# A change to a kernel

A Trainium2 kernel in raw Bass. Each change is traced through the code before it is run; then its result is given, and at the end why.

## The inputs

From the reference program:

~~~python
kernel_name = 'mk_decoder_preln_d1_seqx_r4_6c532a'
~~~

The reference program's inputs, by name, type and shape:

~~~text
x: float32 [16, 128, 512]
ctx_2048: float32 [16, 128, 512]
L0_attn_w_qkv: float32 [512, 1536]
L0_attn_w_proj: float32 [512, 512]
L0_xattn_w: float32 [512]
L0_xattn_u: float32 [512]
L0_ffn_Wg: float32 [8, 512]
L0_ffn_W1: float32 [8, 352, 512]
L0_ffn_W2: float32 [8, 352, 512]
L0_ffn_W3: float32 [8, 512, 352]
~~~

## The kernel

This version passes the check below. Parts that the changes do not touch are left out, as marked.

~~~python
from contextlib import ExitStack
import concourse.bass as bass
from concourse import mybir
F32 = mybir.dt.float32
F32R = mybir.dt.float32r
U32 = mybir.dt.uint32
I32 = mybir.dt.int32
ALU = mybir.AluOpType
ACT = mybir.ActivationFunctionType
AX_X = mybir.AxisListType.X
P = 128
D = 512
KD = D // P
H = 16
HD = D // H
HB = P // HD
NEG = -1e38
EPS = 1e-5
E = 8
FH = 352
KF = 3
W12 = KD * 2 * FH
WE = W12 + KF * D
NS = 40
WQ = WE // 4
SCALE = float(HD) ** -0.5
CONSTS = [("ident", P), ("cos", HD), ("sin", HD), ("iota", P), ("tri", P), ("ones", P), ("mask", P),
          ("thr", 15), ("tok", 32), ("spare", 1)]
def wait_prev(eng, sem, n):
    if isinstance(n, int) and n <= 0:
        return
    eng.wait_ge(sem, n)
def decoder(nc, x, ctxT, w_qkv, w_proj, wkv_wu, wgT, w_moe, consts, x3_dram, out):
    B = x.shape[0] // P
    with ExitStack() as ctx:
        def sb(name, shape, dt=F32):
            return ctx.enter_context(nc.sbuf_tensor(name, shape, dt))
        def ps(name, shape):
            return ctx.enter_context(nc.psum_tensor(name, shape, F32))
        def sem(name):
            return ctx.enter_context(nc.semaphore(name))
        t0 = ps("t0", [P, D])
        vp = ps("vp", [P, D])
        qk_ps = ps("qk_ps", [P, 2, D])
        tp = ps("tp", [P, 2, D])
# ... lines 46 to 53 left out
        wexp = wbig[:].rearrange("p (b s n) -> p b s n", b=2, s=2)
        wraw = sb("wraw", [P, WE])
# ... lines 56 to 88 left out
        o_sb = sb("o_sb", [P, D])
# ... lines 90 to 94 left out
        kn = sb("kn", [P, D])
        kT = sb("kT", [P, D])
# ... lines 97 to 121 left out
        names = """const_in w_tab_in wg_in stats1 mean1 lnv1 rstd1_ok xn_ok xnT_ps xhi xlo q_ps k_ps v_ps
        rope_a rope_b rope_c qk_ok ropeq_read ropek_read v_ok qT_ps kT_ps qT_ok kb_ok zero_ok s_ps
        mx_ok nb_ok exp_ok pt_ps pt_ok pv_ps rinv_ok o_ok oT_ps ohi olo proj_ps x1_ok st2 mv2_ok
        ln2 rs2 kn_ok knT_ps kT_ok vT_in ev_ok tab_ok om_ok kk_ok dm_ok rla rlb ea_ok ez_ok p_ok q_ok ap_ok
        nd_ok lnd rd_ok y_ok yT_ps x2_ok st3 mv3_ok ln3 rs3 x3_ok x3_out ones_ok wsplit_act wsplit_dve
        out_done wlo_ok whi_ok x2_out spare_out x3T_ps x3T_ok sc_ps sc_ok top_ok oh_ok
        ds_ok e12_ok rk_ps sl_ok sel_ok inv_ps tab_set step m_idg m_xg m_xT m_xhi m_xlo m_gu m_silu m_h m_hT
        m_hhi m_hlo m_y m_yok m_sc held held_x held_y""".split()
# ... lines 130 to 136 left out
        def schedule(eng, body):
            for i in range(5):
                body(i, True, i >= 1, i >= 2, i >= 3, i >= 4)
            with eng.Fori(5, B) as i:
                body(i, True, True, True, True, True)
            for i in range(B, B + 4):
                body(i, False, i < B + 1, i < B + 2, i < B + 3, True)
        def slots(eng, body):
            n = eng.value_load(nslot[0:1, 0:1], min_val=E - 3, max_val=NS - 4) + 3
            for k in range(3):
                body(k, True, k >= 1, k >= 2)
            with eng.Fori(3, n) as k:
                body(k, True, True, True)
            body(n, False, True, True)
            body(n + 1, False, False, True)
        def split_next(eng, k, rest):
            code = eng.value_load(tab[0:1, 1, bass.ds(k - 2, 1)], min_val=8, max_val=8 * E + 7)
            for half in range(2):
                with eng.If((code >> half) & 1 == 1):
                    other = (code >> 2) & 1
                    nxt = code >> 3
                    if not rest and half == 0:
                        wait_prev(eng, s["m_y"], k - 2)
                    if not rest:
                        eng.wait_ge(wraw_in[half], 16 * nxt + 16)
                    for q in (2 * half, 2 * half + 1):
                        a = q * WQ
                        hi = wexp[:, bass.ds(other, 1), 0, a:a + WQ].rearrange("p o n -> p (o n)")
                        lo = wexp[:, bass.ds(other, 1), 1, a:a + WQ].rearrange("p o n -> p (o n)")
                        if rest:
                            eng.wait_ge(s["whi_ok"], 4 * nxt + q + 1)
                            nc.vector.tensor_tensor(lo, wraw[:, a:a + WQ], hi.bitcast(F32), ALU.subtract).then_inc(s["wlo_ok"], 1)
                        else:
                            nc.scalar.activation(hi, wraw[:, a:a + WQ], ACT.Copy).then_inc(s["whi_ok"], 1)
        sel_p = wexp[:, 1].rearrange("p s n -> p (s n)")[:, 0:2 * B * P].rearrange("p (a n) -> p a n", n=P)
        sel_v = wexp[:, 1].rearrange("p s n -> p (s n)")[:, 2 * B * P:2 * B * (P + 3 * NS)].rearrange(
            "p (a v n) -> p a v n", v=3, n=NS)
        pos = [0]
        def tmp(*shape):
            n = 1
            for d in shape:
                n *= d
            a = scratch[:, pos[0]:pos[0] + n]
            pos[0] += n
            if len(shape) == 1:
                return a
            names = "abcd"[:len(shape)]
            return a.rearrange(f"p ({' '.join(names)}) -> p {' '.join(names)}", **dict(zip(names, shape)))
# ... lines 185 to 191 left out
        def _(pool):
            def rotate(i, A, Bs, U, C, Ds):
                e = i - 4
                if Ds:
                    pool.wait_ge(s["rd_ok"], e + 1)
                    wait_prev(pool, s["yT_ps"], e)
                    nc.gpsimd.tensor_tensor(yT[:], apq[:, 0, :], rden[:], ALU.mult).then_inc(s["y_ok"], 1)
                if A:
                    for w, read in enumerate(("ropeq_read", "ropek_read")):
                        pool.wait_ge(s["rope_a"], 2 * i + w + 1)
                        pool.wait_ge(s[read], 2 * i + 2)
                        nc.gpsimd.tensor_tensor(qk[:, w, :], qk[:, w, :], rot[:, w, :], ALU.add).then_inc(s["qk_ok"], 1)
# ... lines 204 to 210 left out
            def gather():
                nc.gpsimd.indirect_dma_start(xn[:], None, x3_dram, bass.IndirectOffsetOnAxis(ap=idg[:], axis=0)).then_inc(s["m_xg"], 16)
            pool.wait_ge(s["m_idg"], 1)
            gather()
            def carry(c, sem):
                nc.gpsimd.tensor_tensor(holdp[:, c:c + 1], holdp[:, 2:3], holdp[:, 2:3], ALU.add).then_inc(sem, 1)
            def scatter(j):
                wait_prev(pool, s["held_y"], j)
                pool.wait_ge(s["m_yok"], j + 1)
                carry(1, s["held_y"])
                nc.gpsimd.indirect_dma_start(out, bass.IndirectOffsetOnAxis(ap=ids_out[:], axis=0), o_sb[:], None,
                                             compute_op=ALU.add).then_inc(s["m_sc"], 16)
            def moe(k, X, M1, M2):
                if X:
                    wait_prev(pool, s["held_x"], k)
                    pool.wait_ge(s["m_idg"], k + 2)
                    pool.wait_ge(s["m_xT"], k + 1)
                    carry(0, s["held_x"])
                    gather()
                if M2 and not (isinstance(k, int) and k < 3):
                    scatter(k - 3)
            slots(pool, moe)
# ... lines 233 to 237 left out
        def _(sp):
            sp.dma_start(cst[:], consts).then_inc(s["const_in"], 16)
            xv = x.rearrange("(b t) d -> t b d", t=P)
            sp.dma_start(xres[:, 0:1, :], xv[:, 0:1, :]).then_inc(x_in[0], 16)
            for k in range(KD):
                sp.dma_start(wqkv_raw[:, k, :], w_qkv[k * P:(k + 1) * P, :]).then_inc(wq_in[k], 16)
            sp.dma_start(wproj_raw, w_proj.rearrange("(k p) n -> p k n", p=P)).then_inc(wp_in, 16)
            sp.dma_start(wg_sb[:], wgT).then_inc(s["wg_in"], 16)
            sp.dma_start(wu_in[:], wkv_wu).then_inc(s["w_tab_in"], 16)
            for g, (a, b) in enumerate(groups[1:]):
                sp.dma_start(xres[:, a:b, :], xv[:, a:b, :]).then_inc(x_in[g + 1], 16)
            sp.wait_ge(s["zero_ok"], 1)
            sp.dma_start(x3_dram[B * P:B * P + P, :], o_sb[:]).then_inc(s["spare_out"], 16)
            sp.dma_start(out[B * P:B * P + P, :], o_sb[:]).then_inc(s["spare_out"], 16)
            def load_expert(e):
                for half in range(2):
                    if e > 0:
                        sp.wait_ge(s["wlo_ok"], 4 * (e - 1) + 2 * half + 2)
                    a = 2 * half * WQ
                    sp.dma_start(wraw[:, a:a + 2 * WQ], w_moe[e][:, a:a + 2 * WQ]).then_inc(wraw_in[half], 16)
            def body(i, A, Bs, U, C, Ds):
                if isinstance(i, int) and i == B + 2:
                    load_expert(1)
                if C:
                    c = i - 3
                    wait_prev(sp, s["ev_ok"], c)
                    sp.dma_start(vT[:].rearrange("p (k t) -> p k t", k=KD), ctxT[bass.ds(c, 1)].rearrange("o p k t -> p (o k) t")).then_inc(s["vT_in"], 16)
                if isinstance(i, int) and i == B:
                    sp.wait_ge(s["kT_ps"], B)
                    load_expert(0)
                if Ds:
                    e = i - 4
                    sp.wait_ge(s["x2_ok"], e + 1)
                    sp.dma_start(out[bass.ds(e * P, P), :], xres[:, bass.ds(e, 1), :].rearrange("p o n -> p (o n)")).then_inc(s["x2_out"], 16)
                    sp.wait_ge(s["x3_ok"], e + 1)
                    sp.dma_start(x3_dram[bass.ds(e * P, P), :], x3n[:]).then_inc(s["x3_out"], 16)
            schedule(sp, body)
            for e in range(2, E):
                load_expert(e)
            sp.wait_ge(s["x2_out"], 16 * B)
            sp.wait_ge(s["x3_out"], 16 * B)
        @block.tensor
        def _(pe):
            def three(dst, k, hi, lo, w_hi, w_lo, first, last):
                pe.matmul(dst, hi[:, k, :], w_hi, start=first, stop=False)
                pe.matmul(dst, hi[:, k, :], w_lo, start=False, stop=False)
                return pe.matmul(dst, lo[:, k, :], w_hi, start=False, stop=last)
            def turn(dst, src):
                for k in range(KD):
                    mm = pe.transpose(dst[:, k * P:(k + 1) * P], src[:, k * P:(k + 1) * P], idm)
                return mm
            def project(dst, hi, lo, w_hi, w_lo, a):
                for k in range(KD):
                    mm = three(dst, k, hi, lo, w_hi[:, k, a:a + D], w_lo[:, k, a:a + D], k == 0, k == KD - 1)
                return mm
            pe.wait_ge(s["const_in"], 16)
            def body(i, A, Bs, U, C, Ds):
                t, u, c, e = i - 1, i - 2, i - 3, i - 4
                def score(j):
                    pe.matmul(so[:, j % 2, :], qT[:, j, :], kblk[:, j].rearrange("p r n -> p (r n)"),
                              start=True, stop=True).then_inc(s["s_ps"], 1)
                def turn_prob(j):
                    pe.wait_ge(s["exp_ok"], 4 * t + j + 1)
                    for r in range(HB):
                        mm = pe.transpose(tp[:, j % 2, r * P:(r + 1) * P], prob[:, HB * j + r, :], idm)
                    mm.then_inc(s["pt_ps"], 1)
                def pv(j):
                    for r in range(HB):
                        h = HB * j + r
                        a = (h % 8) * (HD + 1)
                        mm = pe.matmul(so[:, h // 8, a:a + HD + 1], probT[:, h, :], vext[:, h, :], start=True, stop=True)
                    mm.then_inc(s["pv_ps"], 1)
                if C:
                    pe.wait_ge(s["kn_ok"], c + 1)
                    if isinstance(i, int) and i <= 4:
                        pe.wait_ge(s["xlo"], i)
                    else:
                        pe.wait_ge(s["sc_ok"], e)
                    turn(t0[:], kn).then_inc(s["knT_ps"], 1)
                if Bs:
                    pe.wait_ge(s["qk_ok"], 2 * t + 2)
                    wait_prev(pe, s["pt_ok"], 4 * t)
                    turn(tp[:, 0, :], qk[:, 0, :]).then_inc(s["qT_ps"], 1)
                    turn(tp[:, 1, :], qk[:, 1, :]).then_inc(s["kT_ps"], 1)
                if Bs:
                    if isinstance(i, int) and i <= 2:
                        wait_prev(pe, s["v_ok"], t)
                    else:
                        pe.wait_ge(s["x1_ok"], i - 2)
                    project(vp[:], xnT_hi, xnT_lo, wqkv_hi, wqkv_lo, 2 * D).then_inc(s["v_ps"], 1)
                if A:
                    pe.wait_ge(s["xn_ok"], i + 1)
                    if C:
                        pe.wait_ge(s["kT_ok"], c + 1)
                    else:
                        wait_prev(pe, s["xlo"], i)
                    turn(t0[:], xn).then_inc(s["xnT_ps"], 1)
                if Bs:
                    pe.wait_ge(s["qT_ok"], t + 1)
                    pe.wait_ge(s["kb_ok"], 4 * t + 4)
                    wait_prev(pe, s["o_ok"], 2 * t)
                    score(0)
                    score(1)
                if U:
                    pe.wait_ge(s["o_ok"], 2 * u + 2)
                    if Bs:
                        pe.wait_ge(s["v_ok"], t + 1)
                    else:
                        pe.wait_ge(s["x1_ok"], u)
                    turn(vp[:], o_sb).then_inc(s["oT_ps"], 1)
                if A:
                    if isinstance(i, int) and i == 0:
                        pe.wait_ge(s["wsplit_dve"], KD)
                        pe.wait_ge(s["wsplit_act"], KD)
                    pe.wait_ge(s["xhi"], i + 1)
                    pe.wait_ge(s["xlo"], i + 1)
                    wait_prev(pe, s["ropeq_read"], 2 * i)
                    project(qk_ps[:, 0, :], xnT_hi, xnT_lo, wqkv_hi, wqkv_lo, 0).then_inc(s["q_ps"], 1)
                if Bs:
                    pe.wait_ge(s["exp_ok"], 4 * t + 1)
                    score(2)
                    turn_prob(0)
                    pe.wait_ge(s["exp_ok"], 4 * t + 2)
                    score(3)
                    turn_prob(1)
                if Ds:
                    pe.wait_ge(s["y_ok"], e + 1)
                    if A:
                        pe.wait_ge(s["xlo"], i + 1)
                    elif C:
                        pe.wait_ge(s["kT_ok"], c + 1)
                    else:
                        pe.wait_ge(s["sc_ok"], e)
                    turn(t0[:], yT).then_inc(s["yT_ps"], 1)
                if U:
                    if isinstance(i, int) and i == 2:
                        pe.wait_ge(s["wsplit_dve"], KD + 1)
                        pe.wait_ge(s["wsplit_act"], KD + 1)
                    pe.wait_ge(s["ohi"], u + 1)
                    pe.wait_ge(s["olo"], u + 1)
                    project(vp[:], oT_hi, oT_lo, wproj_hi, wproj_lo, 0).then_inc(s["proj_ps"], 1)
                if A:
                    wait_prev(pe, s["ropek_read"], 2 * i)
                for k in range(KD):
                    if A:
                        mm = three(qk_ps[:, 1, :], k, xnT_hi, xnT_lo, wqkv_hi[:, k, D:2 * D], wqkv_lo[:, k, D:2 * D],
                                   k == 0, k == KD - 1)
                        if k == KD - 1:
                            mm.then_inc(s["k_ps"], 1)
                    if Bs and k < 2:
                        if k == 0:
                            pe.wait_ge(s["exp_ok"], 4 * t + 3)
                        pe.wait_ge(s["pt_ok"], 4 * t + k + 1)
                        pv(k)
                if Bs:
                    pe.wait_ge(s["pt_ok"], 4 * t + 1)
                    turn_prob(2)
                    pe.wait_ge(s["pt_ok"], 4 * t + 2)
                    turn_prob(3)
                if Ds:
                    pe.wait_ge(s["x3_ok"], e + 1)
                    turn(t0[:], x3n).then_inc(s["x3T_ps"], 1)
                if Bs:
                    pe.wait_ge(s["pt_ok"], 4 * t + 3)
                    pv(2)
                if Ds:
                    if isinstance(i, int) and i == 4:
                        pe.wait_ge(s["wg_in"], 16)
                    pe.wait_ge(s["x3T_ok"], e + 1)
                    for k in range(KD):
                        mm = pe.matmul(t0[:, 0:E], x3T[:, k * P:(k + 1) * P], wg_sb[:, k, :], start=k == 0, stop=k == KD - 1)
                    mm.then_inc(s["sc_ps"], 1)
                if Bs:
                    pe.wait_ge(s["pt_ok"], 4 * t + 4)
                    pv(3)
            schedule(pe, body)
            pe.wait_ge(s["oh_ok"], 3)
            pe.matmul(t0[:, 0:P], at["tri"], picked, start=True, stop=True)
            pe.matmul(t0[:, P:2 * P], at["ones"], picked, start=True, stop=True).then_inc(s["rk_ps"], 1)
            pe.wait_ge(s["sel_ok"], 2)
            for a in range(2 * B):
                mm = pe.matmul(vp[:, 0:3 * NS], sel_p[:, a, :], sel_v[:, a].rearrange("p v n -> p (v n)"),
                               start=a == 0, stop=a == 2 * B - 1)
            mm.then_inc(s["inv_ps"], 1)
            pe.wait_ge(s["tab_set"], 1)
            def moe(k, X, M1, M2):
# ... lines 424 to 428 left out
                if M2:
                    pe.wait_ge(s["m_h"], k - 1)
                    wait_prev(pe, s["m_hlo"], k - 2)
                    for f in range(KF):
                        n = min(P, FH - f * P)
                        mm = pe.transpose(vp[0:n, f * P:(f + 1) * P], hsb[:, f * P:f * P + n], idm)
                    mm.then_inc(s["m_hT"], 1)
                if X:
                    pe.wait_ge(s["m_xg"], 16 * (k + 1))
                    wait_prev(pe, s["m_xlo"], k)
                    turn(t0[:], xn).then_inc(s["m_xT"], 1)
                if M1:
                    pe.wait_ge(s["wlo_ok"], 4 * need)
                    pe.wait_ge(s["m_xlo"], k)
                    wait_prev(pe, s["m_h"], k - 1)
                    for g in range(2):
                        for f in range(KD):
                            a = f * 2 * FH + g * FH
                            w_hi = wexp[:, bass.ds(par1, 1), 0, a:a + FH].rearrange("p o n -> p (o n)")
                            w_lo = wexp[:, bass.ds(par1, 1), 1, a:a + FH].rearrange("p o n -> p (o n)")
                            mm = three(qk_ps[:, g, 0:FH], f, xnT_hi, xnT_lo, w_hi, w_lo, f == 0, f == KD - 1)
                    mm.then_inc(s["m_gu"], 1)
                if M2:
                    pe.wait_ge(s["m_hlo"], k - 1)
                    wait_prev(pe, s["m_yok"], k - 2)
                    for f in range(KF):
                        n = min(P, FH - f * P)
                        a = W12 + f * D
                        w_hi = wexp[0:n, bass.ds(par2, 1), 0, a:a + D].rearrange("p o n -> p (o n)")
                        w_lo = wexp[0:n, bass.ds(par2, 1), 1, a:a + D].rearrange("p o n -> p (o n)")
                        mm = three(tp[:, 0, :], f, oT_hi[0:n], oT_lo[0:n], w_hi, w_lo, f == 0, f == KF - 1)
                    mm.then_inc(s["m_y"], 1)
            slots(pe, moe)
        @block.scalar
        def _(act):
            nc.scalar.preload_act_table_set("natural_log_exp_and_others")
            for k in range(KD):
                act.wait_ge(wq_in[k], 16)
                nc.scalar.activation(wqkv_hi[:, k, :], wqkv_raw[:, k, :], ACT.Copy).then_inc(s["wsplit_act"], 1)
            act.wait_ge(wp_in, 16)
            nc.scalar.activation(wproj_hi, wproj_raw, ACT.Copy).then_inc(s["wsplit_act"], 1)
            for g, (a, b) in enumerate(groups):
                act.wait_ge(s["mean1"], b)
                nc.scalar.activation(ln1[:, a:b], mv1[:, a:b, 1], ACT.Ln, bias=eps_c[:, 0:1]).then_inc(s["lnv1"], 1)
                act.wait_ge(s["lnv1"], g + 1)
                nc.scalar.activation(rstd1[:, a:b], ln1[:, a:b], ACT.Exp, scale=-0.5).then_inc(s["rstd1_ok"], 1)
            def body(i, A, Bs, U, C, Ds):
                t, u, c, e = i - 1, i - 2, i - 3, i - 4
                def exps(j):
                    act.wait_ge(s["nb_ok"], 4 * t + j + 1)
                    wait_prev(act, s["pt_ps"], 4 * t + j - 3 if not isinstance(t, int) or t > 0 else 0)
                    for r in range(HB):
                        h = HB * j + r
                        a = nc.scalar.activation(prob[:, h, :], so[:, j % 2, r * P:(r + 1) * P], ACT.Exp,
                                                 bias=nb[:, h:h + 1], scale=SCALE)
                    a.then_inc(s["exp_ok"], 1)
                def take_prob(j):
                    act.wait_ge(s["pt_ps"], 4 * t + j + 1)
                    wait_prev(act, s["pv_ps"], 4 * t if not isinstance(t, int) or t > 0 else 0)
                    nc.scalar.activation(probT[:, HB * j:HB * j + HB, :].rearrange("p h n -> p (h n)"),
                                         tp[:, j % 2, :], ACT.Copy).then_inc(s["pt_ok"], 1)
                def take_o():
                    act.wait_ge(s["oT_ps"], u + 1)
                    wait_prev(act, s["proj_ps"], u)
                    nc.scalar.activation(oT_hi[:].rearrange("p k n -> p (k n)"), vp[:], ACT.Copy).then_inc(s["ohi"], 1)
                if C:
                    act.wait_ge(s["knT_ps"], c + 1)
                    wait_prev(act, s["kk_ok"], c)
                    nc.scalar.activation(kT[:], t0[:], ACT.Copy).then_inc(s["kT_ok"], 1)
                if U and not Bs:
                    take_o()
                    for q in range(4):
                        if q % 2 == 0:
                            act.wait_ge(wraw_in[q // 2], 16)
                        nc.scalar.activation(wexp[:, 0, 0, q * WQ:(q + 1) * WQ], wraw[:, q * WQ:(q + 1) * WQ],
                                             ACT.Copy).then_inc(s["whi_ok"], 1)
                if Bs:
                    act.wait_ge(s["kT_ps"], t + 1)
                    if isinstance(i, int) and i == 1:
                        act.wait_ge(s["zero_ok"], 1)
                    for r in range(HB):
                        nc.scalar.activation(kblk[HD * r:HD * r + HD, :, r, :],
                                             tp[HD * r:HD * r + HD, 1, :].rearrange("p (k n) -> p k n", k=KD),
                                             ACT.Copy).then_inc(s["kb_ok"], 1)
                if Bs:
                    act.wait_ge(s["v_ps"], t + 1)
                    wait_prev(act, s["pv_ps"], 4 * t)
                    nc.scalar.activation(vext[:, :, 0:HD], vp[:].rearrange("p (h d) -> p h d", h=H),
                                         ACT.Copy).then_inc(s["v_ok"], 1)
                if A:
                    act.wait_ge(s["xnT_ps"], i + 1)
                    wait_prev(act, s["v_ps"], i)
                    nc.scalar.activation(xnT_hi[:].rearrange("p k n -> p (k n)"), t0[:], ACT.Copy).then_inc(s["xhi"], 1)
                if C:
                    act.wait_ge(s["dm_ok"], c + 1)
# ... lines 524 to 527 left out
                if Bs:
                    exps(1)
                if U and Bs:
                    take_o()
                if Bs:
# ... lines 533 to 546 left out
                    act.wait_ge(s["rla"], c + 1)
                    nc.scalar.activation(ea[:], relu[:, 0:2, :], ACT.Exp, scale=-1.0).then_inc(s["ea_ok"], 1)
                if Bs:
                    exps(3)
                if Ds:
                    act.wait_ge(s["mv3_ok"], e + 1)
                    nc.scalar.activation(rstd3[:, 0:1], mv3[:, 1:2], ACT.Ln, bias=eps_c[:, 0:1]).then_inc(s["ln3"], 1)
                    act.wait_ge(s["ln3"], e + 1)
                    nc.scalar.activation(rstd3[:, 1:2], rstd3[:, 0:1], ACT.Exp, scale=-0.5).then_inc(s["rs3"], 1)
                if U:
                    act.wait_ge(s["mv2_ok"], u + 1)
                    nc.scalar.activation(rstd2[:, 0:1], mv2[:, 1:2], ACT.Ln, bias=eps_c[:, 0:1]).then_inc(s["ln2"], 1)
                    act.wait_ge(s["ln2"], u + 1)
                    nc.scalar.activation(rstd2[:, 1:2], rstd2[:, 0:1], ACT.Exp, scale=-0.5).then_inc(s["rs2"], 1)
                if Bs:
                    take_prob(2)
                if Bs:
                    take_prob(3)
                if Ds:
                    act.wait_ge(s["x3T_ps"], e + 1)
                    wait_prev(act, s["sc_ps"], e)
                    if C:
                        act.wait_ge(s["ez_ok"], c + 1)
                    nc.scalar.activation(x3T, t0[:], ACT.Copy).then_inc(s["x3T_ok"], 1)
                if C:
                    act.wait_ge(s["nd_ok"], c + 1)
                    wait_prev(act, s["y_ok"], c)
                    nc.scalar.activation(rden[:], apq[:, 1, :], ACT.Ln).then_inc(s["lnd"], 1)
                    act.wait_ge(s["lnd"], c + 1)
                    nc.scalar.activation(rden[:], rden[:], ACT.Exp, scale=-1.0).then_inc(s["rd_ok"], 1)
            schedule(act, body)
            act.wait_ge(s["ds_ok"], 1)
            nc.scalar.activation(e12, ds12, ACT.Exp).then_inc(s["e12_ok"], 1)
            act.wait_ge(s["tab_set"], 1)
            def moe(k, X, M1, M2):
                if M2:
                    act.wait_ge(s["m_hT"], k - 1)
                    wait_prev(act, s["m_y"], k - 2)
                    nc.scalar.activation(oT_hi[:, 0:KF, :].rearrange("p k n -> p (k n)"), vp[:, 0:KF * P],
                                         ACT.Copy).then_inc(s["m_hhi"], 1)
                    split_next(act, k, False)
                if M1:
# ... lines 589 to 591 left out
                if X:
                    act.wait_ge(s["m_xT"], k + 1)
                    wait_prev(act, s["m_gu"], k)
                    nc.scalar.activation(xnT_hi[:].rearrange("p k n -> p (k n)"), t0[:], ACT.Copy).then_inc(s["m_xhi"], 1)
            slots(act, moe)
        @block.vector
        def _(dve):
            v = nc.vector
            v.memset(eps_c[:], EPS)
            for tile in (kblk, omax, pq, o_sb):
                v.memset(tile[:], 0.0)
            v.memset(vext[:, :, HD:HD + 1], 1.0).then_inc(s["zero_ok"], 1)
            dve.wait_ge(s["zero_ok"], 1)
            for g, (lo, hi) in enumerate(groups):
# ... lines 606 to 610 left out
                if g == 0:
                    for k in range(KD):
                        dve.wait_ge(s["wsplit_act"], k + 1)
                        v.tensor_tensor(wqkv_lo[:, k, :], wqkv_raw[:, k, :], wqkv_hi[:, k, :].bitcast(F32),
                                        ALU.subtract).then_inc(s["wsplit_dve"], 1)
                    dve.wait_ge(s["wsplit_act"], KD + 1)
                    v.tensor_tensor(wproj_lo, wproj_raw, wproj_hi.bitcast(F32),
                                    ALU.subtract).then_inc(s["wsplit_dve"], 1)
            dve.wait_ge(s["w_tab_in"], 16)
            v.tensor_copy(wtab[:, 0], wu_in[:, 0, :].rearrange("p (k o) -> p k o", o=1).broadcast_to([P, KD, P])).then_inc(s["tab_ok"], 1)
# ... lines 621 to 626 left out
            def normalise(dst, src, mean, rstd):
                return v.tensor_scalar(dst, src, mean, rstd, ALU.subtract, ALU.mult)
            def top(a, b):
                dve.wait_ge(s["sc_ok"], b)
                for tile in range(a, b):
                    v.max(top8[:, tile, :], sc_all[:, tile, :]).then_inc(s["top_ok"], 1)
                for tile in range(a, b):
                    dve.wait_ge(s["top_ok"], tile + 1)
                    v.max_index(idx8[:, tile, :], top8[:, tile, :], sc_all[:, tile, :]).then_inc(s["step"], 1)
            def body(i, A, Bs, U, C, Ds):
                t, u, c, e = i - 1, i - 2, i - 3, i - 4
                def maxes(j):
                    dve.wait_ge(s["s_ps"], 4 * t + j + 1)
                    v.tensor_reduce(mx[:, HB * j:HB * j + HB], so[:, j % 2, :].rearrange("p (r n) -> p r n", r=HB),
                                    AX_X, ALU.max).then_inc(s["mx_ok"], 1)
                    dve.wait_ge(s["mx_ok"], 4 * t + j + 1)
                    v.tensor_scalar(nb[:, HB * j:HB * j + HB], mx[:, HB * j:HB * j + HB], -SCALE, None,
                                    ALU.mult).then_inc(s["nb_ok"], 1)
                def rope(w, ready, read):
                    dve.wait_ge(s[ready], i + 1)
                    wait_prev(dve, s["qk_ok"], 2 * i)
                    src = qk_ps[:, w, :].rearrange("p (h d) -> p h d", h=H)
                    cosb = cos_sb.rearrange("p (o d) -> p o d", o=1).broadcast_to([P, H, HD])
                    v.tensor_tensor(rot[:, w, :].rearrange("p (h d) -> p h d", h=H), src, cosb,
                                    ALU.mult).then_inc(s["rope_a"], 1)
                    s4 = qk_ps[:, w, :].rearrange("p (h d two) -> p h d two", h=H, two=2)
                    d4 = qk[:, w, :].rearrange("p (h d two) -> p h d two", h=H, two=2)
                    for a in range(2):
                        sn = sin_sb.rearrange("p (o d two) -> p o d two", o=1, two=2)[:, :, :, a].broadcast_to([P, H, HD // 2])
                        v.tensor_tensor(d4[:, :, :, a], s4[:, :, :, 1 - a], sn, ALU.mult).then_inc(s[read], 1)
                if A:
                    if isinstance(i, int):
                        dve.wait_ge(s["rstd1_ok"], sum(i >= a for a, b in groups))
                    elif A:
                        dve.wait_ge(s["rstd1_ok"], len(groups))
                    wait_prev(dve, s["xnT_ps"], i)
                    normalise(xn[:], xres[:, bass.ds(i, 1), :].rearrange("p o n -> p (o n)"), mv1[:, bass.ds(i, 1), 0], rstd1[:, bass.ds(i, 1)]).then_inc(s["xn_ok"], 1)
                if Bs:
                    dve.wait_ge(s["qT_ps"], t + 1)
                    v.tensor_copy(qT[:].rearrange("p k n -> p (k n)"), tp[:, 0, :]).then_inc(s["qT_ok"], 1)
                def rest_o():
                    dve.wait_ge(s["ohi"], u + 1)
                    v.tensor_tensor(oT_lo[:].rearrange("p k n -> p (k n)"), vp[:],
                                    oT_hi[:].rearrange("p k n -> p (k n)").bitcast(F32), ALU.subtract).then_inc(s["olo"], 1)
                if U and not Bs:
                    rest_o()
                if C:
                    dve.wait_ge(s["kT_ok"], c + 1)
                    v.tensor_tensor_scan(omax[:, 1:], wtab[:, 0].rearrange("p k n -> p (k n)"), kT[:], 0.0, ALU.add, ALU.max).then_inc(s["om_ok"], 1)
                    v.tensor_tensor(kk[:], kT[:].rearrange("p (o n) -> p o n", o=1).broadcast_to([P, 2, D]),
                                    wtab[:].rearrange("p a k n -> p a (k n)"), ALU.subtract).then_inc(s["kk_ok"], 1)
                    dve.wait_ge(s["om_ok"], c + 1)
                    dve.wait_ge(s["kk_ok"], c + 1)
                    v.tensor_tensor(kk[:], omax[:, 0:D].rearrange("p (o n) -> p o n", o=1).broadcast_to([P, 2, D]),
                                    kk[:], ALU.subtract).then_inc(s["dm_ok"], 1)
                if A:
                    dve.wait_ge(s["xhi"], i + 1)
                    v.tensor_tensor(xnT_lo[:].rearrange("p k n -> p (k n)"), t0[:],
                                    xnT_hi[:].rearrange("p k n -> p (k n)").bitcast(F32), ALU.subtract).then_inc(s["xlo"], 1)
                if Bs:
                    maxes(0)
                    maxes(1)
                if A:
                    rope(0, "q_ps", "ropeq_read")
                if U and Bs:
                    rest_o()
                if Bs:
                    maxes(2)
                    maxes(3)
                if Ds:
                    xr = xres[:, bass.ds(e, 1), :].rearrange("p o n -> p (o n)")
                    dve.wait_ge(s["yT_ps"], e + 1)
                    v.tensor_tensor(xr, xr, t0[:], ALU.add).then_inc(s["x2_ok"], 1)
                    dve.wait_ge(s["x2_ok"], e + 1)
                    v.memset(hold[:], 0.0)
                    v.bn_stats(bst3[:], xr).then_inc(s["st3"], 1)
                    dve.wait_ge(s["st3"], e + 1)
                    v.memset(hold[:], 0.0)
                    v.bn_aggr(mv3[:], bst3[:]).then_inc(s["mv3_ok"], 1)
                if isinstance(i, int) and i == B + 2:
                    top(0, B - 2)
                if isinstance(i, int) and i == B + 3:
                    top(B - 2, B - 1)
                if C:
                    ez4 = ez[:].rearrange("p (a b) n -> p a b n", b=2)
                    dve.wait_ge(s["ez_ok"], c + 1)
                    dve.wait_ge(s["vT_in"], 16 * (c + 1))
                    v.tensor_tensor(ez4[:, :, 0, :], ez4[:, :, 1, :],
                                    vT[:].rearrange("p (o n) -> p o n", o=1).broadcast_to([P, 2, D]), ALU.mult).then_inc(s["ev_ok"], 1)
                if U and not Bs:
                    for q in range(4):
                        dve.wait_ge(s["whi_ok"], q + 1)
                        v.tensor_tensor(wexp[:, 0, 1, q * WQ:(q + 1) * WQ], wraw[:, q * WQ:(q + 1) * WQ],
                                        wexp[:, 0, 0, q * WQ:(q + 1) * WQ].bitcast(F32), ALU.subtract).then_inc(s["wlo_ok"], 1)
                if U:
                    xu = xres[:, bass.ds(u, 1), :].rearrange("p o n -> p (o n)")
                    dve.wait_ge(s["proj_ps"], u + 1)
                    v.tensor_tensor(xu, xu, vp[:], ALU.add).then_inc(s["x1_ok"], 1)
                    dve.wait_ge(s["x1_ok"], u + 1)
                    v.memset(hold[:], 0.0)
                    v.bn_stats(bst2[:], xu).then_inc(s["st2"], 1)
                    dve.wait_ge(s["st2"], u + 1)
                    v.memset(hold[:], 0.0)
                    v.bn_aggr(mv2[:], bst2[:]).then_inc(s["mv2_ok"], 1)
                if C:
                    dve.wait_ge(s["ea_ok"], c + 1)
                    v.tensor_tensor_scan(pq[:, 1, 1:], ea[:, 0, :], ez[:, 1, :], 0.0, ALU.mult, ALU.add).then_inc(s["q_ok"], 1)
                if Ds:
                    dve.wait_ge(s["rs3"], e + 1)
                    wait_prev(dve, s["x3_out"], 16 * e)
                    normalise(x3n[:], xr, mv3[:, 0:1], rstd3[:, 1:2]).then_inc(s["x3_ok"], 1)
                if C:
                    dve.wait_ge(s["ev_ok"], c + 1)
                    v.tensor_tensor_scan(pq[:, 0, 1:], ea[:, 0, :], ez[:, 0, :], 0.0, ALU.mult, ALU.add).then_inc(s["p_ok"], 1)
                if U:
                    dve.wait_ge(s["rs2"], u + 1)
                    wait_prev(dve, s["knT_ps"], u)
                    normalise(kn[:], xu, mv2[:, 0:1], rstd2[:, 1:2]).then_inc(s["kn_ok"], 1)
                if A:
                    rope(1, "k_ps", "ropek_read")
# ... lines 747 to 753 left out
                if Ds:
                    dve.wait_ge(s["sc_ps"], e + 1)
                    v.tensor_scalar(sc_all[:, bass.ds(e, 1), :].rearrange("p o n -> p (o n)"), t0[:, 0:E], 0.0, None,
                                    ALU.add).then_inc(s["sc_ok"], 1)
                if Bs:
                    for half in range(2):
# ... lines 760 to 762 left out
                        dve.wait_ge(s["rinv_ok"], 2 * t + half + 1)
                        wait_prev(dve, s["oT_ps"], t)
                        if isinstance(i, int) and i == 1:
                            dve.wait_ge(s["spare_out"], 32)
                        v.tensor_tensor(o_sb[:, half * D // 2:(half + 1) * D // 2].rearrange("p (h d) -> p h d", h=8),
                                        ov[:, :, 0:HD],
                                        rinv[:, 8 * half:8 * half + 8].rearrange("p (h o) -> p h o", o=1).broadcast_to([P, 8, HD]),
                                        ALU.mult).then_inc(s["o_ok"], 1)
            schedule(dve, body)
            nstep = [0]
            def then(ins):
                nstep[0] += 1
                ins.then_inc(s["step"], 1)
                dve.wait_ge(s["step"], nstep[0])
            top(B - 1, B)
            nstep[0] += B
            dve.wait_ge(s["top_ok"], B)
            v.tensor_tensor(ds12, top8[:, :, 1], top8[:, :, 0], ALU.subtract).then_inc(s["ds_ok"], 1)
            dve.wait_ge(s["step"], nstep[0])
            then(v.tensor_copy(idxf, idx8[:, :, 0:2].rearrange("p b k -> p k b")))
# ... lines 783 to 798 left out
            v.tensor_copy(vals[:, :, 1], phi[:].bitcast(F32))
            then(v.tensor_tensor(vals[:, :, 2], pkf, phi[:].bitcast(F32), ALU.subtract))
            dve.wait_ge(s["rk_ps"], 1)
            tot, cum, cmp, cnt, last, first = tmp(E, B), tmp(E, B), tmp(E, B - 1), tmp(E), tmp(E), tmp(E)
            then(v.tensor_copy(tot, t0[:, P:2 * P].rearrange("p (b e) -> p e b", e=E)))
            then(v.tensor_tensor_scan(cum.rearrange("p e b -> p (e b)"), at["mask"], tot.rearrange("p e b -> p (e b)"),
                                      0.0, ALU.mult, ALU.add))
# ... lines 806 to 808 left out
            then(v.tensor_scalar(cnt, cnt, 1.0, None, ALU.add))
            then(v.tensor_tensor_scan(last, at["ones"][:, 0:E], cnt, 0.0, ALU.mult, ALU.add))
            then(v.tensor_tensor(first, last, cnt, ALU.subtract))
            then(v.tensor_tensor(cum, cum, tot, ALU.subtract))
            then(v.tensor_scalar(first, first, float(P), None, ALU.mult))
            then(v.tensor_tensor(cum, cum, first.rearrange("p (e o) -> p e o", o=1).broadcast_to([P, E, B]), ALU.add))
            sl, pr, row = tmp(B, E), tmp(2, B * E), tmp(2 * B)
            then(v.tensor_tensor(sl, t0[:, 0:P].rearrange("p (b e) -> p b e", e=E), cum.rearrange("p e b -> p b e"), ALU.add))
            then(v.tensor_tensor(pr, oh.rearrange("p a b e -> p a (b e)"),
                                 sl.rearrange("p b e -> p (b e)").rearrange("p (o n) -> p o n", o=1).broadcast_to([P, 2, B * E]), ALU.mult))
# ... lines 819 to 836 left out
            then(v.tensor_tensor(sc, at["iota"][:, 0:NS].rearrange("p (n o) -> p n o", o=1).broadcast_to([P, NS, E]),
                                 last.rearrange("p (o e) -> p o e", o=1).broadcast_to([P, NS, E]), ALU.is_ge))
            then(v.tensor_reduce(es, sc, AX_X, ALU.add))
            v.memset(prev[:, 0:1], 1.0)
            v.memset(prev[:, NS:NS + 1], 1.0)
            then(v.tensor_tensor(prev[:, 1:NS], es[:, 1:NS], es[:, 0:NS - 1], ALU.subtract))
            half2, more, odd, own = tmp(NS), tmp(NS), tmp(NS), tmp(NS)
            v.tensor_copy(tab[:, 0, :], es)
# ... lines 845 to 871 left out
            def moe(k, X, M1, M2):
                if M2:
                    dve.wait_ge(s["m_hhi"], k - 1)
                    v.tensor_tensor(oT_lo[:, 0:KF, :].rearrange("p k n -> p (k n)"), vp[:, 0:KF * P],
                                    oT_hi[:, 0:KF, :].rearrange("p k n -> p (k n)").bitcast(F32), ALU.subtract).then_inc(s["m_hlo"], 1)
                    split_next(dve, k, True)
                if M1:
# ... lines 879 to 881 left out
                if X:
                    dve.wait_ge(s["m_xhi"], k + 1)
                    v.tensor_tensor(xnT_lo[:].rearrange("p k n -> p (k n)"), t0[:],
                                    xnT_hi[:].rearrange("p k n -> p (k n)").bitcast(F32), ALU.subtract).then_inc(s["m_xlo"], 1)
                if X:
                    dve.wait_ge(s["m_xg"], 16 * (k + 2))
                    v.tensor_scalar(idg[:], ids_sb[:, bass.ds(k + 2, 1)], 0.0, None, ALU.add).then_inc(s["m_idg"], 1)
                if M2:
                    dve.wait_ge(s["m_y"], k - 1)
                    wait_prev(dve, s["m_sc"], 16 * (k - 2))
                    v.tensor_scalar(ids_out[:], ids_sb[:, bass.ds(k - 2, 1)], 0.0, None, ALU.add)
                    v.tensor_scalar(o_sb[:], tp[:, 0, :], w_sb[:, bass.ds(k - 2, 1)], None, ALU.mult).then_inc(s["m_yok"], 1)
            slots(dve, moe)
def kernel(**inputs):
# ... lines 896 to 899 left out
    T, DM, HW = 128, 512, 32
    a = {n: np.ascontiguousarray(v) for n, v in inputs.items()}
    NB = a["x"].shape[0]
# ... lines 903 to 906 left out
    NE, FF, KB = a["L0_ffn_W1"].shape[0], a["L0_ffn_W1"].shape[1], DM // 128
# ... lines 908 to 917 left out
    consts = {
        "ident": np.eye(128), "cos": np.repeat(np.cos(angle), 2, axis=-1), "sin": sin, "iota": col(row),
        "tri": np.triu(np.ones((128, 128)), 1), "ones": np.ones((128, 128)),
        "mask": col(np.tile(np.arange(NB) > 0, NE)), "thr": col(128 * np.arange(1, NB)),
        "tok": row[:, None] + 1 + 128 * np.tile(np.arange(NB), 2)[None, :], "spare": NB * T + 1 + row[:, None],
# ... lines 923 to 933 left out
    args = [nc.dram_tensor(n, v.shape, mybir.dt.from_np(v.dtype), kind="ExternalInput").ap() for n, v in arrays.items()]
    x3 = nc.dram_tensor("x3n_rows", (NB * T + 128, DM), F32).ap()
    out = nc.dram_tensor("y_out", (NB * T + 128, DM), F32, kind="ExternalOutput").ap()
# ... lines 937 to 940 left out
~~~

## The check

Each version is built for the chip and then run in the instruction-level simulator with its race detector on. The run must end, and the outputs must be finite and agree with the reference within bounds. A version can fail by a data race, a semaphore race, a deadlock, NaN or inf, wrong values, a read of memory that it has not written, or a refusal by the build. The simulator fills memory that was never written with NaN and refuses most reads of bytes that still belong to an earlier tile.

## Change 1, to the kernel above

~~~diff
--- before.py
+++ after.py
@@ -307,13 +307,25 @@
                         a = (h % 8) * (HD + 1)
                         mm = pe.matmul(so[:, h // 8, a:a + HD + 1], probT[:, h, :], vext[:, h, :], start=True, stop=True)
                     mm.then_inc(s["pv_ps"], 1)
-                if C:
+                def turn_kn(c):
                     pe.wait_ge(s["kn_ok"], c + 1)
-                    if isinstance(i, int) and i <= 4:
-                        pe.wait_ge(s["xlo"], i)
+                    if isinstance(i, int) and i > B:
+                        pe.wait_ge(s["pt_ok"], 4 * B)
+                        pe.wait_ge(s["kT_ok"], c)
+                        turn(tp[:, 0, :], kn).then_inc(s["knT_ps"], 1)
                     else:
-                        pe.wait_ge(s["sc_ok"], e)
-                    turn(t0[:], kn).then_inc(s["knT_ps"], 1)
+                        if isinstance(i, int) and i <= 4:
+                            pe.wait_ge(s["xlo"], i)
+                        else:
+                            pe.wait_ge(s["sc_ok"], e)
+                        turn(t0[:], kn).then_inc(s["knT_ps"], 1)
+                last = isinstance(i, int) and i == B + 1
+                if last:
+                    pe.wait_ge(s["o_ok"], 2 * u + 2)
+                    pe.wait_ge(s["x1_ok"], u)
+                    turn(vp[:], o_sb).then_inc(s["oT_ps"], 1)
+                if C and not (isinstance(i, int) and i == B + 2):
+                    turn_kn(c)
                 if Bs:
                     pe.wait_ge(s["qk_ok"], 2 * t + 2)
                     wait_prev(pe, s["pt_ok"], 4 * t)
@@ -338,12 +350,9 @@
                     wait_prev(pe, s["o_ok"], 2 * t)
                     score(0)
                     score(1)
-                if U:
+                if U and not last:
                     pe.wait_ge(s["o_ok"], 2 * u + 2)
-                    if Bs:
-                        pe.wait_ge(s["v_ok"], t + 1)
-                    else:
-                        pe.wait_ge(s["x1_ok"], u)
+                    pe.wait_ge(s["v_ok"], t + 1)
                     turn(vp[:], o_sb).then_inc(s["oT_ps"], 1)
                 if A:
                     if isinstance(i, int) and i == 0:
@@ -364,7 +373,7 @@
                     pe.wait_ge(s["y_ok"], e + 1)
                     if A:
                         pe.wait_ge(s["xlo"], i + 1)
-                    elif C:
+                    elif Bs:
                         pe.wait_ge(s["kT_ok"], c + 1)
                     else:
                         pe.wait_ge(s["sc_ok"], e)
@@ -376,6 +385,8 @@
                     pe.wait_ge(s["ohi"], u + 1)
                     pe.wait_ge(s["olo"], u + 1)
                     project(vp[:], oT_hi, oT_lo, wproj_hi, wproj_lo, 0).then_inc(s["proj_ps"], 1)
+                if last:
+                    turn_kn(B - 1)
                 if A:
                     wait_prev(pe, s["ropek_read"], 2 * i)
                 for k in range(KD):
@@ -487,14 +498,17 @@
                     wait_prev(act, s["pv_ps"], 4 * t if not isinstance(t, int) or t > 0 else 0)
                     nc.scalar.activation(probT[:, HB * j:HB * j + HB, :].rearrange("p h n -> p (h n)"),
                                          tp[:, j % 2, :], ACT.Copy).then_inc(s["pt_ok"], 1)
+                def take_kT(c):
+                    act.wait_ge(s["knT_ps"], c + 1)
+                    wait_prev(act, s["kk_ok"], c)
+                    nc.scalar.activation(kT[:], tp[:, 0, :] if isinstance(i, int) and i > B else t0[:],
+                                         ACT.Copy).then_inc(s["kT_ok"], 1)
                 def take_o():
                     act.wait_ge(s["oT_ps"], u + 1)
                     wait_prev(act, s["proj_ps"], u)
                     nc.scalar.activation(oT_hi[:].rearrange("p k n -> p (k n)"), vp[:], ACT.Copy).then_inc(s["ohi"], 1)
-                if C:
-                    act.wait_ge(s["knT_ps"], c + 1)
-                    wait_prev(act, s["kk_ok"], c)
-                    nc.scalar.activation(kT[:], t0[:], ACT.Copy).then_inc(s["kT_ok"], 1)
+                if C and not (isinstance(i, int) and i == B + 2):
+                    take_kT(c)
                 if U and not Bs:
                     take_o()
                     for q in range(4):
@@ -562,6 +576,8 @@
                     take_prob(2)
                 if Bs:
                     take_prob(3)
+                if isinstance(i, int) and i == B + 1:
+                    take_kT(B - 1)
                 if Ds:
                     act.wait_ge(s["x3T_ps"], e + 1)
                     wait_prev(act, s["sc_ps"], e)
@@ -679,6 +695,15 @@
                     dve.wait_ge(s["kk_ok"], c + 1)
                     v.tensor_tensor(kk[:], omax[:, 0:D].rearrange("p (o n) -> p o n", o=1).broadcast_to([P, 2, D]),
                                     kk[:], ALU.subtract).then_inc(s["dm_ok"], 1)
+                def first_rest(quarters):
+                    for q in quarters:
+                        dve.wait_ge(s["whi_ok"], q + 1)
+                        v.tensor_tensor(wexp[:, 0, 1, q * WQ:(q + 1) * WQ], wraw[:, q * WQ:(q + 1) * WQ],
+                                        wexp[:, 0, 0, q * WQ:(q + 1) * WQ].bitcast(F32), ALU.subtract).then_inc(s["wlo_ok"], 1)
+                if isinstance(i, int) and i == B + 2:
+                    first_rest((0, 1))
+                if isinstance(i, int) and i == B + 3:
+                    first_rest((2, 3))
                 if A:
                     dve.wait_ge(s["xhi"], i + 1)
                     v.tensor_tensor(xnT_lo[:].rearrange("p k n -> p (k n)"), t0[:],
@@ -713,11 +738,6 @@
                     dve.wait_ge(s["vT_in"], 16 * (c + 1))
                     v.tensor_tensor(ez4[:, :, 0, :], ez4[:, :, 1, :],
                                     vT[:].rearrange("p (o n) -> p o n", o=1).broadcast_to([P, 2, D]), ALU.mult).then_inc(s["ev_ok"], 1)
-                if U and not Bs:
-                    for q in range(4):
-                        dve.wait_ge(s["whi_ok"], q + 1)
-                        v.tensor_tensor(wexp[:, 0, 1, q * WQ:(q + 1) * WQ], wraw[:, q * WQ:(q + 1) * WQ],
-                                        wexp[:, 0, 0, q * WQ:(q + 1) * WQ].bitcast(F32), ALU.subtract).then_inc(s["wlo_ok"], 1)
                 if U:
                     xu = xres[:, bass.ds(u, 1), :].rearrange("p o n -> p (o n)")
                     dve.wait_ge(s["proj_ps"], u + 1)
~~~

### Trace

1. The hunks in order.
 - PE: new `turn_kn(c)`. For int i > B it waits `pt_ok` 4B and `kT_ok` c, then writes `tp[:, 0, :]`. Otherwise it writes `t0` as before. New flag `last` (i == B+1) moves the `o_sb` transpose into `vp` to the front. `turn_kn(c)` is skipped at B+2.
 - PE: the later U block runs only when not `last` and waits `v_ok`.
 - PE: in Ds, the `kT_ok` wait is guarded by Bs instead of C; otherwise `sc_ok` e.
 - PE: after the projection at B+1, `turn_kn(B - 1)`.
 - ACT: `take_kT(c)` reads `tp[:, 0]` for i > B. It is skipped at B+2, with an extra call for B-1 late in B+1.
 - DVE: `first_rest` replaces the four-quarter `wlo` block of B+1. Quarters 0,1 go to B+2 and quarters 2,3 to B+3. It touches `whi_ok`, `wlo_ok`, `wexp`, `wraw`.

2. Flags in the tail, from `body(i, False, i < B + 1, i < B + 2, i < B + 3, True)`:
 - i=B: Bs, U, C, Ds.
 - i=B+1: U, C, Ds (u=B-1, c=B-2, e=B-3).
 - i=B+2: C, Ds (c=B-1, e=B-2).
 - i=B+3: Ds only (e=B-1).
 For i=0..4 and inside the Fori loop, `last` is False and `i > B` is never taken, so the old waits hold. U there implies Bs, so `v_ok` t+1 is unchanged.

3. Is `tp[:, 0, :]` free at B+1? Its last reader is `take_prob(2)` at t=B-1, which gives `pt_ok` 4B-1. The wait is for 4B, so that read has completed. `tp[:, 0]` is 512 fp32, one bank of its own. `take_prob(3)`, on the other bank, is finished too. The second use at B+1, `turn_kn(B-1)`, waits `kT_ok` B-1, which the first `take_kT(B-2)` posts after reading. Both writes are ordered.

4. `vp` at the front of B+1: its previous content is the projection of u=B-2, read by DVE before `x1_ok` B-1. The wait `x1_ok` u = B-1 covers that. `o_ok` 2B means both halves of `o_sb` are written. ACT `take_o` waits `oT_ps` B, and DVE `rest_o` follows with `ohi` B. PE's projection waits for both. This agrees with the old order.

5. `t0` at B+1: the `yT` transpose now waits `sc_ok` B-3. The last `t0` value of i=B is the score of e=B-4, whose read posts `sc_ok` number B-3. The `kn` of i=B in `t0` was already consumed, since at i=B Bs is True and `kT_ok` c+1 is waited. At B+2 the wait is `sc_ok` B-2, posted at the end of DVE's B+1. No reader of `t0` is left uncovered.

6. Does `turn_kn(B-1)` at B+1 stall PE against DVE? It needs `kn_ok` B. DVE makes that after `proj_ps` B (issued by PE before it), `rs2` B (issued by ACT before its late `take_kT`), and `knT_ps` B-1 (first `turn_kn`). DVE's Ds part there needs `yT_ps` B-2, also before it, and `rs3` B-2, likewise from ACT before `take_kT(B-1)`. ACT's late `take_kT(B-1)` needs `kk_ok` B-1, posted by DVE early in B+1. The x3 transpose and `x3T_ps` come after on both PE and ACT. No cycle is visible here; the omitted lines of ACT and DVE bodies are not judged.

7. The overwrite of `kT` by the late copy: DVE's scan and subtraction for c=B-2 read `kT`. `kk_ok` B-1 follows both in DVE's queue, which is strict FIFO as the PSUM page of the Trainium skill states for VectorE. The guard is the same one that older trips use, one value per trip. At B+2 DVE waits `kT_ok` B, already posted.

8. Who waits on the `wlo_ok` increments that moved? SP's `load_expert(e)` has, for e > 0, `sp.wait_ge(s["wlo_ok"], 4 * (e - 1) + 2 * half + 2)`. For e=1 that is 2 for half 0 and 4 for half 1. SP runs it at `i == B + 2`, as the first thing in its body:
 - wait `wlo_ok` 2, DMA half 0;
 - wait `wlo_ok` 4, DMA half 1;
 - then C with c=B-1: wait `ev_ok` B-1, DMA `vT`, `vT_in` reaches 16B;
 - then the Ds stores.

9. DVE at B+2 runs `first_rest((0, 1))`, so `wlo_ok` becomes 2. `whi_ok` 2 is available, since ACT split all four quarters at B+1 and `wraw_in` was filled by `load_expert(0)` at SP's i=B. SP's first wait passes. Quarters 2 and 3 are issued only in DVE's i=B+3.

10. Can DVE reach B+3? Still in B+2, under C, it meets `dve.wait_ge(s["vT_in"], 16 * (c + 1))` with c=B-1, that is 16B. The loads so far are c=0..B-2, which total 16(B-1). The missing one is SP's load of B+2, queued behind the wait for `wlo_ok` 4. SP therefore waits for DVE's B+3, while DVE waits in B+2 for SP.

11. Is there another source for either side? `wlo_ok` is otherwise incremented in `split_next(dve, k, True)`, after the schedule, also on DVE. `vT_in` appears in print only at SP's C block. The counts 4(e-1)+2·half+2 and 16(c+1) leave no room for extra increments. In the kernel before the change, all four quarters were issued in DVE's B+1, ahead of the `vT_in` wait, so SP passed.

12. Weighing. The PSUM moves in steps 3 to 7 close by `pt_ok`, `kT_ok`, `x1_ok` and `sc_ok`. The split of the weight remainder over two trips closes a cycle SP → `wlo_ok` 4 → DVE B+3 → `vT_in` 16B → SP, independent of timing. No race found precedes it. The forecast is a hang at i=B+2.

Verdict before the run: it deadlocks (chance of passing: 3 in 100).

### Result

The version deadlocked.

~~~text
DeadlockException: Deadlock detected!
simulate(): machine quiescent with 31 timeline(s) still parked — deadlock:
  Core 0: SP waits for DVE, DVE waits for SP.
  The program has branches, so an instruction said to be still to come may never run.
  Core 0: SP is stuck at I-309 (DMACopy, kerne
~~~

## Trying a fix

Steps 8 to 10 found it. The message's mutual wait of SP and DVE is SP on `wlo_ok` 4 against DVE on `vT_in` 16B; the text is cut at I-309, a DMACopy. SP must issue the last `vT` load before waiting for quarters 2 and 3, so `load_expert(1)` goes last in its B+2 body.

~~~diff
--- before.py
+++ after.py
@@ -257,6 +257,4 @@
                     sp.dma_start(wraw[:, a:a + 2 * WQ], w_moe[e][:, a:a + 2 * WQ]).then_inc(wraw_in[half], 16)
             def body(i, A, Bs, U, C, Ds):
-                if isinstance(i, int) and i == B + 2:
-                    load_expert(1)
                 if C:
                     c = i - 3
@@ -272,4 +270,6 @@
                     sp.wait_ge(s["x3_ok"], e + 1)
                     sp.dma_start(x3_dram[bass.ds(e * P, P), :], x3n[:]).then_inc(s["x3_out"], 16)
+                if isinstance(i, int) and i == B + 2:
+                    load_expert(1)
             schedule(sp, body)
             for e in range(2, E):
~~~

At B+2 SP now needs only `ev_ok` B-1, `x2_ok` B-1 and `x3_ok` B-1, none of which depends on `wlo_ok` 4. DVE then reaches B+3 and runs `first_rest((2, 3))` before it asks for the next `x3_out`. The `wlo_ok` counts 2 and 4 still guard `wraw`. The remaining risk is a fault in the moved PSUM work or an alias in a left-out line, which the hang could have hidden. Chance of passing: 88 in 100.

The patched version passed the check.

The run confirms that the cycle is gone and nothing it hid fails here; the patched version was not run on a chip. The forecast's "needs only" `ev_ok`, `x2_ok` and `x3_ok` at B+2 holds up to the moved load, which still waits there for `wlo_ok` 2 and 4. The patch cures the fault and keeps the change's split. It gives up the early half 0 load, which now follows the `vT` load and both stores.

## Why change 1 failed

A queue that waits for a full count must first issue whatever the producer needs on its way to that count. Here the rule comes from the guard in `load_expert` together with the order of SP's own body.

Before the change the order in SP's body did no harm: DVE issued all four quarters in B+1, ahead of its `vT_in` wait of B+2.

A chip would hang too: the waits form a cycle in the code's semaphore counts, and the Trainium skill's page on hangs lists an unsatisfiable set of waits as a cause. That is not run.

The trace in hindsight. The forecast of a deadlock was right. Steps 8 to 10 decided it, and their counts hold when recomputed.

Step 11 is false in "`vT_in` appears in print only at SP's C block": the name also stands in DVE's `dve.wait_ge(s["vT_in"], 16 * (c + 1))` and in `names`. What stands only in SP's C block is its printed increment, and the conclusion rests on that.

Step 6 left the omitted ACT and DVE lines unjudged. The patched version keeps the PSUM moves of steps 3 to 7 and those lines as they were, so together they passed this check.

To carry over. When increments of a semaphore move to a later trip, find each queue that waits for the full count, and check whether the producer needs something that this queue issues only after that wait.
